# A change to a kernel

A Trainium2 kernel in Tile for eight cores. Each change is traced through the code before it is run; then its result is given, and at the end why.

## The inputs

From the reference program:

~~~python
kernel_name = 'mk_vit_tower_postln_d1_tok_img1024_r4_1adfb1'
~~~

The reference program's inputs, by name, type and shape, before any split over the cores:

~~~text
x: bfloat16 [64, 3, 96, 96]
L0_tok_ln1_g: bfloat16 [768]
L0_tok_ln1_b: bfloat16 [768]
L0_tok_W_proj: bfloat16 [768, 256]
L0_tok_b_proj: bfloat16 [256]
L0_tok_ln2_g: bfloat16 [256]
L0_tok_ln2_b: bfloat16 [256]
L0_tok_cls_token: bfloat16 [1, 1, 256]
L0_tok_pos_emb: bfloat16 [1, 37, 256]
L0_attn_Wq: bfloat16 [256, 256]
L0_attn_bq: bfloat16 [256]
L0_attn_Wk: bfloat16 [256, 256]
L0_attn_bk: bfloat16 [256]
L0_attn_Wv: bfloat16 [256, 256]
L0_attn_bv: bfloat16 [256]
L0_attn_Wo: bfloat16 [256, 256]
L0_attn_bo: bfloat16 [256]
L0_ffn_W_qkv: bfloat16 [256, 768]
L0_ffn_b_qkv: bfloat16 [768]
L0_ffn_W_gate: bfloat16 [256, 8]
L0_ffn_b_gate: bfloat16 [8]
L0_ffn_W_experts: bfloat16 [8, 256, 256]
L0_ffn_b_experts: bfloat16 [8, 256]
~~~

## The kernel

This version passes the check below. Lines that stand in the diff are not repeated here, as marked.

~~~python
import numpy as np
import ml_dtypes
import concourse.bass as bass
import concourse.tile as tile
from concourse import mybir
BF = mybir.dt.bfloat16
F32 = mybir.dt.float32
ALU = mybir.AluOpType
# ... lines 9 to 14 stand in the diff
    c = np.zeros((128, 128 + 5 * 74), np.float32)
    c[:, :128] = np.eye(128)
    for u, base in enumerate((0, 64)):
        for j in range(37):
            c[base + j, 128 + (2 * u) * 74 + j] = 1.0
            c[base + j, 128 + (2 * u + 1) * 74 + 37 + j] = 1.0
    for j in range(74):
        c[j % 37, 128 + 4 * 74 + j] = 1.0
        c[37 + (j % 37 == 0), 128 + 4 * 74 + j] = 1.0
    return c.astype(ml_dtypes.bfloat16)
def kernel(tc, ins, outs):
    nc = tc.nc
    out = outs[0]
    V, S, P, T, Y = nc.vector, nc.scalar, nc.gpsimd, nc.tensor, nc.sync
    cst_d = nc.inline_tensor(_consts(), "cst_tab")
    from contextlib import ExitStack
    es = ExitStack()
    with es:
        W = es.enter_context(tc.sbuf_pool(name="wts", bufs=1))
        wk = es.enter_context(tc.sbuf_pool(name="work", bufs=2))
# ... lines 35 to 44 stand in the diff
        b1 = W.tile([128, 6], BF, name="b1")
        cst = W.tile([128, 128 + 370], BF, name="cst")
        x = ins["x"]
        ones = W.tile([128, 128], BF, name="ones")
        V.memset(ones[:], 1.0)
        warm = W.tile([128, 512], BF, name="warm")
        V.memset(warm[:], 0.0)
        wb = bank(1)
        for _ in range(NWARM):
            T.matmul(wb[:], ones[:], warm[:], start=True, stop=True)
        GB = W.tile([128, 6, 96], BF, name="GB")
        V.memset(GB[:], 0.0)
        xv = x[:, :, :, :].rearrange("(q b) c (h ph) w -> q (b c h) (ph w)", q=2, ph=16)
        Y.dma_start(out=X3[:, 0, :], in_=xv[0])
        S.dma_start(out=cst[:], in_=cst_d[:, :])
        S.dma_start(out=Wr[:].rearrange("p f c e -> p f (c e)"),
                    in_=ins["L0_tok_W_proj"][:, :].rearrange("(f p c) e -> p f (c e)", f=2, c=3))
        S.preload_act_table_set("natural_log_exp_and_others")
        Y.dma_start(out=g1[:].rearrange("p (f c) -> p f c", f=2),
                    in_=ins["L0_tok_ln1_g"][:].rearrange("(f p c) -> p f c", f=2, c=3), allow_slow_non_contiguous=True)
        Y.dma_start(out=X3[:, 1, :], in_=xv[1])
        Y.dma_start(out=b1[:].rearrange("p (f c) -> p f c", f=2),
                    in_=ins["L0_tok_ln1_b"][:].rearrange("(f p c) -> p f c", f=2, c=3), allow_slow_non_contiguous=True)
        ident = cst[:, 0:128]
        sel = [cst[:, 128 + 74 * i:128 + 74 * (i + 1)] for i in range(4)]
        araw = []
        for n in ("Wq", "Wk", "Wv", "Wo"):
            t = W.tile([128, 2, 256], BF, name="raw" + n)
            Y.dma_start(out=t[:], in_=ins["L0_attn_" + n][:, :].rearrange("(o p) i -> p o i", p=128))
            araw.append(t)
        ROWS = W.tile([128, 4, 256], BF, name="ROWS")
        V.memset(ROWS[:], 0.0)
        bprow, bqrow, bq2row, borow = [ROWS[:, i, :] for i in range(4)]
        bgrow = W.tile([128, 8], BF, name="bgrow")
        V.memset(bgrow[:], 0.0)
        BE = W.tile([128, 256], BF, name="BE")
        V.memset(BE[:], 0.0)
        GPr = W.tile([39, 512], BF, name="GPr")
        V.memset(GPr[:], 0.0)
        P.dma_start(out=bprow[0:1], in_=ins["L0_tok_b_proj"][:].unsqueeze(0))
        P.dma_start(out=GPr[37:38, 0:256], in_=ins["L0_tok_ln2_g"][:].unsqueeze(0))
        P.dma_start(out=GPr[0:37, 256:512], in_=ins["L0_tok_pos_emb"][0])
        P.dma_start(out=GPr[37:38, 256:512], in_=ins["L0_tok_ln2_b"][:].unsqueeze(0))
        P.dma_start(out=GPr[38:39, 256:512], in_=ins["L0_tok_cls_token"][0])
        Y.dma_start(out=bqrow[0:1], in_=ins["L0_attn_bq"][:].unsqueeze(0))
        Y.dma_start(out=borow[0:1], in_=ins["L0_attn_bo"][:].unsqueeze(0))
        bvc = W.tile([128, 2], BF, name="bvc")
        Y.dma_start(out=bvc[:], in_=ins["L0_attn_bv"][:].rearrange("(o p) -> p o", p=128), allow_slow_non_contiguous=True)
        Wf = W.tile([128, 2, 768], BF, name="Wf")
        Y.dma_start(out=Wf[:], in_=ins["L0_ffn_W_qkv"][:, :].rearrange("(o p) i -> p o i", p=128))
        Y.dma_start(out=bq2row[0:1], in_=ins["L0_ffn_b_qkv"][0:256].unsqueeze(0))
        Wg = W.tile([128, 2, 8], BF, name="Wg")
        Y.dma_start(out=Wg[:], in_=ins["L0_ffn_W_gate"][:, :].rearrange("(o p) i -> p o i", p=128), allow_slow_non_contiguous=True)
        Y.dma_start(out=bgrow[0:1], in_=ins["L0_ffn_b_gate"][:].unsqueeze(0))
        Y.dma_start(out=BE[0:8, :], in_=ins["L0_ffn_b_experts"][:, :])
        Y.dma_start(out=BE[8:9, :], in_=ins["L0_ffn_b_qkv"][512:768].unsqueeze(0))
        We = W.tile([128, 8, 2, 256], BF, name="We")
        for e in range(0, 8, 2):
            Y.dma_start(out=We[:, e:e + 2].rearrange("p e o f -> p (e o) f"),
                        in_=ins["L0_ffn_W_experts"][e:e + 2].rearrange("e (o p) f -> p (e o) f", p=128))
        XT = [W.tile([128, 6, 2, 74], BF, name=f"XT{q}") for q in range(2)]
        for q in range(2):
            V.memset(XT[q][:, :, :, 0:74:37], 0.0)
        eps5 = W.tile([128, 1], F32, name="eps5")
        V.memset(eps5[:], 1e-5)
        R = W.tile([96, 4, 74], BF, name="R")
        P.memset(R[64:96], 1.0)
        e32 = W.tile([96, 96], BF, name="e32")
        P.memset(e32[:], 0.0)
        P.memset(e32[0:1, 32:33], 1.0)
        e32c = W.tile([96, 1], BF, name="e32c")
        P.memset(e32c[:], 0.0)
        P.memset(e32c[32:33, :], 1.0)
        g1f = W.tile([128, 6], F32, name="g1f")
        P.tensor_copy(g1f[:], g1[:])
        P.tensor_scalar(GB[:, :, 0:1], g1[:].unsqueeze(2), -1.0, None, op0=ALU.mult)
        P.tensor_copy(GB[:, :, 32:33], b1[:].unsqueeze(2))
        WqM = W.tile([128, 2, 4, 128], BF, name="WqM")
        P.memset(WqM[:], 0.0)
        def mask_cols(dst, par):
            return dst.rearrange("p (f two) (g r) -> p f two g r", two=2, r=32)[:, :, par, :, par * 16:par * 16 + 16]
        def head_cols(src, par):
            return src.rearrange("p (f g r) -> p f g r", f=2, r=32)[:, :, :, par * 16:par * 16 + 16]
        Wr6 = Wr[:].rearrange("p f c e -> p (f c) e")
        vps, epsvs = [None, None], [None, None]
        Wp = W.tile([128, 6, 256], BF, name="Wp")
        CB = W.tile([96, 256], BF, name="CB")
        Xw = [W.tile([72, 6, 256], BF, name=f"Xw{q}") for q in range(2)]
        SQ = [W.tile([128, 6, 148], BF, name=f"sq{q}") for q in range(2)]
        XF = [t[:].rearrange("p j u t -> p j (u t)") for t in XT]
        def x_windows(q):
            V.tensor_copy(Xw[q][:].rearrange("p w (a r) -> p w a r", a=16), X3[:, q, :].rearrange("p (a w r) -> p w a r", a=16, w=6))
        def x_transpose(q):
            tiles = []
            for f in range(2):
                t = bank(q)
                tb = t[:, 0:216].bitcast(BF)
                for w in range(6):
                    T.transpose(tb[:, w * 72:(w + 1) * 72], Xw[q][:, w, f * 128:(f + 1) * 128], ident[0:72, 0:72])
                tiles.append(tb)
            return tiles
        def x_evac(q, tiles):
            for f in range(2):
                src_ = tiles[f].rearrange("p (w b c h) -> p c b h w", w=6, b=4, c=3)
                dst_ = XT[q][:, 3 * f:3 * f + 3].rearrange("p c u (b t) -> p c (u b) t", b=2)[:, :, :, 1:37].rearrange("p c b (h w) -> p c b h w", w=6)
                (V.tensor_copy, S.copy)[f](dst_, src_)
            xa, sa = XF[q], SQ[q]
            V.tensor_tensor(sa[:, 0:3], xa[:, 0:3], xa[:, 0:3], op=ALU.mult)
            S.square(sa[:, 3:6], xa[:, 3:6])
        def x_sums(q):
            sp = bank(q)
            for k in range(2):
                for j in range(6):
                    T.matmul(sp[0:64, k * 148:(k + 1) * 148], ones[:, 0:64], (XF[q], SQ[q])[k][:, j, :],
                             start=(j == 0), stop=(j == 5))
            return sp
        def x_stats(q, sp):
            Rq = R[:, 2 * q:2 * q + 2, :].rearrange("p a b -> p (a b)")
            m2 = wk.tile([64, 148], F32, name="m2")
            S.activation(m2[:], sp[0:64, 0:148], ACT.Square, scale=1.0 / 768)
            V.tensor_scalar(Rq[0:32], sp[0:32, 0:148], 1.0 / 768, None, op0=ALU.mult)
            var = wk.tile([64, 148], F32, name="var")
            V.scalar_tensor_tensor(var[:], sp[0:64, 148:296], 1.0 / 768, m2[:], op0=ALU.mult, op1=ALU.subtract)
            lnv = wk.tile([64, 148], F32, name="lnv")
            S.activation(lnv[32:64], var[32:64], ACT.Ln, bias=eps5[32:64])
            S.activation(Rq[32:64], lnv[32:64], ACT.Exp, scale=0.5)
        def x_proj(q):
            vps[q] = vp = bank(q)
            for pr in range(2):
                for j in range(6):
                    T.matmul(vp[0:74, pr * 256:(pr + 1) * 256], XT[q][:, j, pr, :], Wp[:, j, :], start=(j == 0 and pr == 0), stop=False)
        def x_bias(q):
            vp = vps[q]
            for pr in range(2):
                T.matmul(vp[0:74, pr * 256:(pr + 1) * 256], R[:, 2 * q + pr, :], CB[:], start=False, stop=(pr == 1))
            stp = bank(q)
            for u in range(2):
                T.matmul(stp[0:74, u:u + 1], R[:, 2 * q + u, :], e32c[:], start=True, stop=True)
# ... lines 183 to 225 stand in the diff
            P.memset(t[:], 0.0)
            for par in range(2):
                P.tensor_copy(mask_cols(t[:], par), head_cols(src, par))
            BQ.append(t)
        Wq2M = W.tile([128, 2, 4, 128], BF, name="Wq2M")
        P.memset(Wq2M[:], 0.0)
# ... lines 232 to 267 stand in the diff
            for u in range(2):
# ... lines 269 to 287 stand in the diff
                self.li, self.xT, self.wq, self.wk, self.wv, self.bq = li, xT, wq, wk_, wv, bq
                self.V = W.tile([128, 4, 16, 17], BF, name=f"V{li}")
                P.memset(self.V[:, :, :, 16:17], 1.0)
                self.Pt = []
                for q in range(2):
# ... lines 293 to 443 stand in the diff
            eq = every[:, q].rearrange("p r a e -> p r (a e)")
            with tc.collective(replica_groups=[list(range(8))], shared_outs=[eq], sems=1) as cc:
                (recv,) = cc.sems
                inc = cc.remote_dma_broadcast_einops(eq, fin[:, 2 * q:2 * q + 2].rearrange("p a e -> p (a e)"),
                                                     remote_sem=recv, repeat="R p f -> S p R f")
# ... lines 449 to 454 stand in the diff
~~~

## The check

Each version is built for the chip and then run in the instruction-level simulator with its race detector on. The run must end, and the outputs must be finite and agree with the reference within bounds. A version can fail by a data race, a semaphore race, a deadlock, NaN or inf, wrong values, a read of memory that it has not written, or a refusal by the build. The simulator fills memory that was never written with NaN and refuses most reads of bytes that still belong to an earlier tile. Tile gives a tile its slot at its first write; tiles of one tag take their slots in the order in which the code first writes them, while other ready work may be reordered; a deadlock over slots is found when the kernel is built.

## Change 1, to the kernel above

~~~diff
--- before.py
+++ after.py
@@ -9,6 +9,7 @@
 ACT = mybir.ActivationFunctionType
 AX = mybir.AxisListType
 NWARM = 6
+LAG = 3.0
 def input_shard_spec():
     return {"x": (("core_a", "core_b", "hbm"), None, None, None)}
 def _consts():
@@ -35,10 +36,6 @@
         ps = es.enter_context(tc.psum_pool(name="ps", bufs=4))
         def bank(q):
             return ps.tile([128, 512], F32, name=f"ps{q}", tag=f"ps{q}", bufs=4)
-        def fill(q, dep, n):
-            b = bank(q)
-            for _ in range(n):
-                T.matmul(b[:, 0:dep.free_size()], ones[:], dep, start=True, stop=True)
         X3 = W.tile([72, 2, 1536], BF, name="X3")
         Wr = W.tile([128, 2, 3, 256], BF, name="Wr")
         g1 = W.tile([128, 6], BF, name="g1")
@@ -183,43 +180,14 @@
             epsv = wk.tile([74, 2], F32, name="epsv")
             S.activation(epsv[:], stp[0:74, 0:2], ACT.Square, scale=float(np.sqrt(1e-5)))
             epsvs[q] = epsv
-        ET = mybir.EngineType
-        with tc.manual_schedule(engines={ET.PE, ET.DVE, ET.Activation}):
-            x_windows(0)
-            t0 = x_transpose(0)
-            x_windows(1)
-            x_evac(0, t0)
-            t1 = x_transpose(1)
-            sp0 = x_sums(0)
-            x_evac(1, t1)
-            cb = bank(1)
-            T.matmul(cb[0:96, 0:256], e32[:], bprow[0:96], start=True, stop=False)
-            for j in range(6):
-                V.tensor_scalar(Wp[:, j, :], Wr6[:, j, :], g1f[:, j:j + 1], None, op0=ALU.mult)
-                T.matmul(cb[0:96, 0:256], GB[:, j, :], Wr6[:, j, :], start=False, stop=(j == 5))
-            x_stats(0, sp0)
-            S.copy(CB[:], cb[0:96, 0:256])
-            x_proj(0)
-            x_bias(0)
-            sp1 = x_sums(1)
-            x_stats(1, sp1)
-            x_proj(1)
-            x_bias(1)
         WkT = W.tile([128, 2, 256], BF, name="WkT")
         WvT = W.tile([128, 2, 256], BF, name="WvT")
         WoT = W.tile([128, 2, 256], BF, name="WoT")
-        for wi in range(4):
-            pt = bank(wi % 2)
-            ptb = pt[:, 0:256].bitcast(BF).rearrange("p (i o) -> p i o", i=2)
-            for it in range(2):
-                for o in range(2):
-                    T.transpose(ptb[:, it, o * 128:(o + 1) * 128], araw[wi][:, o, it * 128:(it + 1) * 128], ident)
-            if wi == 0:
-                for it in range(2):
-                    for par in range(2):
-                        S.copy(mask_cols(WqM[:, it], par), head_cols(ptb[:, it], par))
-            else:
-                S.copy([None, WkT, WvT, WoT][wi][:], ptb)
+        GP = W.tile([74, 512], BF, name="GP")
+        G2, PB = GP[:, 0:256], GP[:, 256:512]
+        boB = W.tile([74, 256], BF, name="boB")
+        bvb = W.tile([128, 2, 74], BF, name="bvb")
+        P.tensor_copy(bvb[:], bvc[:].unsqueeze(2).broadcast_to([128, 2, 74]))
         BQ = []
         for li, src in enumerate((bqrow, bq2row)):
             t = W.tile([128, 4, 128], BF, name=f"BQ{li}")
@@ -232,36 +200,56 @@
         for it in range(2):
             for par in range(2):
                 P.tensor_copy(mask_cols(Wq2M[:, it], par), head_cols(Wf[:, it, 0:256], par))
-        gp = bank(1)
-        T.matmul(gp[0:74, :], cst[0:39, 424:498], GPr[:], start=True, stop=True)
-        GP = W.tile([74, 512], BF, name="GP")
-        S.copy(GP[:], gp[0:74, :])
-        G2, PB = GP[:, 0:256], GP[:, 256:512]
-        pb = bank(0)
-        bvb = W.tile([128, 2, 74], BF, name="bvb")
-        P.tensor_copy(bvb[:], bvc[:].unsqueeze(2).broadcast_to([128, 2, 74]))
-        for it in range(2):
-            T.matmul(pb[0:74, 0:256], bvb[:, it, :], WoT[:, it, :], start=(it == 0), stop=False)
-        T.matmul(pb[0:74, 0:256], ones[:, 0:74], borow[:], start=False, stop=True)
-        boB = W.tile([74, 256], BF, name="boB")
-        S.copy(boB[:], pb[0:74, 0:256])
-        def ln(dst, src, eps):
-            st = wk.tile([74, 2, 6], F32, name="st", bufs=4)
-            mv = wk.tile([74, 2, 2], F32, name="mv", bufs=4)
-            for u in range(2):
-                V.bn_stats(st[:, u], src[:, u])
-            for u in range(2):
-                V.bn_aggr(mv[:, u], st[:, u])
-            l = wk.tile([74, 2], F32, name="l", bufs=4)
-            rs = wk.tile([74, 2], F32, name="rs", bufs=4)
-            if eps is None:
-                S.activation(l[:], mv[:, :, 1], ACT.Ln, bias=eps5[0:74])
+        ones2 = W.tile([128, 148], BF, name="ones2")
+        P.memset(ones2[:], 1.0)
+        def prep_w(wi, q):
+            pt = bank(q)
+            ptb = pt[:, 0:256].bitcast(BF).rearrange("p (i o) -> p i o", i=2)
+            for it in range(2):
+                for o in range(2):
+                    T.transpose(ptb[:, it, o * 128:(o + 1) * 128], araw[wi][:, o, it * 128:(it + 1) * 128], ident)
+            if wi == 0:
+                for it in range(2):
+                    for par in range(2):
+                        S.copy(mask_cols(WqM[:, it], par), head_cols(ptb[:, it], par))
             else:
-                V.tensor_tensor(l[:], mv[:, :, 1], eps, op=ALU.add)
-                S.activation(l[:], l[:], ACT.Ln)
-            S.activation(rs[:], l[:], ACT.Exp, scale=-0.5)
-            for u in range(2):
-                V.tensor_scalar(dst[:, u], src[:, u], mv[:, u, 0:1], rs[:, u:u + 1], op0=ALU.subtract, op1=ALU.mult)
+                S.copy([None, WkT, WvT, WoT][wi][:], ptb)
+        def prep_gp(q):
+            gp = bank(q)
+            T.matmul(gp[0:74, :], cst[0:39, 424:498], GPr[:], start=True, stop=True)
+            S.copy(GP[:], gp[0:74, :])
+        def prep_bo(q):
+            pb = bank(q)
+            for it in range(2):
+                T.matmul(pb[0:74, 0:256], bvb[:, it, :], WoT[:, it, :], start=(it == 0), stop=False)
+            T.matmul(pb[0:74, 0:256], ones[:, 0:74], borow[:], start=False, stop=True)
+            S.copy(boB[:], pb[0:74, 0:256])
+        class LN:
+            def __init__(self, dst, src, eps):
+                self.dst, self.src, self.eps = dst, src, eps
+            def stats(self):
+                st = wk.tile([74, 2, 6], F32, name="st", bufs=4)
+                self.mv = wk.tile([74, 2, 2], F32, name="mv", bufs=4)
+                for u in range(2):
+                    V.bn_stats(st[:, u], self.src[:, u])
+                for u in range(2):
+                    V.bn_aggr(self.mv[:, u], st[:, u])
+            def rstd(self):
+                mv = self.mv
+                l = wk.tile([74, 2], F32, name="l", bufs=4)
+                self.rs = rs = wk.tile([74, 2], F32, name="rs", bufs=4)
+                if self.eps is None:
+                    S.activation(l[:], mv[:, :, 1], ACT.Ln, bias=eps5[0:74])
+                else:
+                    V.tensor_tensor(l[:], mv[:, :, 1], self.eps, op=ALU.add)
+                    S.activation(l[:], l[:], ACT.Ln)
+                S.activation(rs[:], l[:], ACT.Exp, scale=-0.5)
+            def apply(self):
+                rs, mv = self.rs, self.mv
+                nm = wk.tile([74, 1], F32, name="nmr", bufs=4)
+                V.scalar_tensor_tensor(nm[:], mv[:, 1, 0:1], -1.0, rs[:, 1:2], op0=ALU.mult, op1=ALU.mult)
+                V.tensor_scalar(self.dst[:, 0], self.src[:, 0], mv[:, 0, 0:1], rs[:, 0:1], op0=ALU.subtract, op1=ALU.mult)
+                S.activation(self.dst[:, 1], self.src[:, 1], ACT.Identity, scale=rs[:, 1:2], bias=nm[:])
         def transpose_to(dst, src, q):
             t = bank(q)
             tb = t[:, 0:148].bitcast(BF).rearrange("p (u f q) -> p u f q", u=2, f=2)
@@ -269,19 +257,15 @@
                 for ft in range(2):
                     T.transpose(tb[:, u, ft, :], src[:, u, ft * 128:(ft + 1) * 128], ident[0:74, 0:74])
             S.copy(dst, tb)
-        def rows(t, u):
-            return t[0:74, u * 256:(u + 1) * 256]
+        def pairs(t):
+            return t[0:74].rearrange("p (u e) -> p u e", u=2)
         h_tm = W.tile([74, 4, 256], BF, name="h_tm")
         hres = W.tile([74, 4, 256], BF, name="hres")
         hT = W.tile([128, 4, 2, 74], BF, name="hT")
-        for q in range(2):
-            zn = wk.tile([74, 2, 256], BF, name="zn")
-            ln(zn[:], vps[q][0:74].rearrange("p (u e) -> p u e", u=2), epsvs[q][:])
-            hq = h_tm[:, 2 * q:2 * q + 2, :]
-            V.tensor_tensor(zn[:], zn[:], G2.unsqueeze(1).broadcast_to([74, 2, 256]), op=ALU.mult)
-            V.tensor_tensor(hq, zn[:], PB.unsqueeze(1).broadcast_to([74, 2, 256]), op=ALU.add)
-            P.tensor_tensor(hres[:, 2 * q:2 * q + 2, :], hq, boB[:].unsqueeze(1).broadcast_to([74, 2, 256]), op=ALU.add)
-            transpose_to(hT[:, 2 * q:2 * q + 2], hq, q)
+        h2 = W.tile([74, 4, 256], BF, name="h2")
+        h2T = W.tile([128, 4, 2, 74], BF, name="h2T")
+        fin = W.tile([74, 4, 256], BF, name="fin")
+        RZ = [W.tile([128, 2, 2, 16], F32, name=f"RZ{q}") for q in range(2)]
         PAD = 32
         class Attn:
             def __init__(self, li, xT, wq, wk_, wv, bq):
@@ -293,151 +277,201 @@
                     t = W.tile([128, 1184 + PAD], BF, name=f"Pt{li}{q}")
                     P.memset(t[:, 1184:], 1.0)
                     self.Pt.append(t)
+                self.QK = [W.tile([128, 6, 2, 74], BF, name=f"QK{li}{q}") for q in range(2)]
                 self.A = [[W.tile([128, 256], BF, name=f"A{li}{q}{a}") for a in range(2)] for q in range(2)]
-            def scores(self, q):
-                QK = W.tile([128, 6, 2, 74], BF, name=f"QK{self.li}{q}")
+                self.sb = [None, None]
+            def qk(self, q, half):
                 xq = self.xT[:, 2 * q:2 * q + 2]
-                for half in range(2):
-                    qk = bank(q)
-                    for k, s in enumerate(((0, 1, 4), (2, 3, 5))[half]):
-                        o_ = qk[:, k * 148:(k + 1) * 148].rearrange("p (u c) -> p u c", u=2)
-                        if s < 4:
-                            T.matmul(qk[:, k * 148:(k + 1) * 148], self.bq[:, s, :], ones2[:], start=True, stop=False)
-                        for it in range(2):
-                            w_ = self.wq[:, it, s, :] if s < 4 else self.wk[:, it, (s - 4) * 128:(s - 3) * 128]
-                            T.matmul(o_, w_, xq[:, :, it, :], start=(it == 0 and s >= 4), stop=(it == 1))
-                    (V.tensor_copy if half == 0 else S.copy)(
-                        QK[:, 3 * half:3 * half + 3].rearrange("p s u c -> p (s u c)"), qk[:, 0:444])
-                vp_ = bank(q)
-                for u in range(2):
+                t = bank(q)
+                for k in range(3):
+                    o_ = t[:, k * 148:(k + 1) * 148].rearrange("p (u c) -> p u c", u=2)
+                    s = 2 * half + k
+                    if k < 2:
+                        T.matmul(t[:, k * 148:(k + 1) * 148], self.bq[:, s, :], ones2[:], start=True, stop=False)
                     for it in range(2):
-                        T.matmul(vp_[0:64, u * 256:(u + 1) * 256], xq[:, u, it, 0:64], self.wv[:, it, :], start=(it == 0), stop=(it == 1))
+                        w_ = self.wq[:, it, s, :] if k < 2 else self.wk[:, it, half * 128:(half + 1) * 128]
+                        T.matmul(o_, w_, xq[:, :, it, :], start=(it == 0 and k == 2), stop=(it == 1))
+                (S.copy, V.tensor_copy)[half](self.QK[q][:, 3 * half:3 * half + 3].rearrange("p s u c -> p (s u c)"), t[:, 0:444])
+            def v(self, q):
+                xq = self.xT[:, 2 * q:2 * q + 2]
+                t = bank(q)
+                for u in range(2):
                     for it in range(2):
-                        T.matmul(vp_[64:101, u * 256:(u + 1) * 256], xq[:, u, it, 37:74], self.wv[:, it, :], start=(it == 0), stop=(it == 1))
-                V.tensor_copy(self.V[0:101, 2 * q:2 * q + 2, :, 0:16], vp_[0:101].rearrange("p (u h d) -> p u h d", u=2, h=16))
+                        T.matmul(t[0:64, u * 256:(u + 1) * 256], xq[:, u, it, 0:64], self.wv[:, it, :], start=(it == 0), stop=(it == 1))
+                    for it in range(2):
+                        T.matmul(t[64:101, u * 256:(u + 1) * 256], xq[:, u, it, 37:74], self.wv[:, it, :], start=(it == 0), stop=(it == 1))
+                S.copy(self.V[0:101, 2 * q:2 * q + 2, :, 0:16], t[0:101].rearrange("p (u h d) -> p u h d", u=2, h=16))
+            def scores(self, q, ft, D=None):
+                if ft == 0:
+                    self.sb[q] = [bank(q) for _ in range(4)]
+                sb, QK, last = self.sb[q], self.QK[q], D is None
+                for i_ in (range(3), range(3, 4)):
+                    for u, i in [(u, i) for u in range(2) for i in i_]:
+                        r = slice(32 * i, 32 * i + 32)
+                        c = slice((u * 2 + ft) * 74, (u * 2 + ft) * 74 + 74)
+                        T.matmul(sb[i][0:64, c], QK[r, 3 * ft + 2, u, 0:64],
+                                 QK[r, 3 * ft:3 * ft + 2, u, 0:37], start=True, stop=last, tile_position=(32 * i, 0))
+                        if not last:
+                            T.matmul(sb[i][0:64, c], ones[0:37, 0:64], D[i][0:37, c], start=False, stop=True, tile_position=(0, 0))
+                        T.matmul(sb[i][64:101, c], QK[r, 3 * ft + 2, u, 37:74],
+                                 QK[r, 3 * ft:3 * ft + 2, u, 37:74], start=True, stop=last, tile_position=(32 * i, 64))
+                        if not last:
+                            T.matmul(sb[i][64:101, c], ones[64:101, 0:37], D[i][64:101, c], start=False, stop=True, tile_position=(64, 64))
+            def exps(self, q):
+                for i in range(4):
+                    S.activation(self.Pt[q][0:101, i * 296:(i + 1) * 296], self.sb[q][i][0:101, 0:296], ACT.Exp, scale=0.25)
+            def row_max(self, q):
+                QK, D = self.QK[q], []
                 sb = [bank(q) for _ in range(4)]
-                for ft in range(2):
-                    for u in range(2):
-                        for i in range(4):
-                            r = slice(32 * i, 32 * i + 32)
-                            c0 = (u * 2 + ft) * 74
-                            T.matmul(sb[i][0:64, c0:c0 + 74], QK[r, 3 * ft + 2, u, 0:64],
-                                     QK[r, 3 * ft:3 * ft + 2, u, 0:37], start=True, stop=True, tile_position=(32 * i, 0))
-                            T.matmul(sb[i][64:101, c0:c0 + 74], QK[r, 3 * ft + 2, u, 37:74],
-                                     QK[r, 3 * ft:3 * ft + 2, u, 37:74], start=True, stop=True, tile_position=(32 * i, 64))
+                idq = wk.tile([128, 37], BF, name="idq", bufs=1)
+                V.tensor_tensor(idq[:], ident[:, 0:37], ident[:, 64:101], op=ALU.add)
                 for i in range(4):
-                    S.activation(self.Pt[q][0:101, i * 296:(i + 1) * 296], sb[i][0:101, 0:296], ACT.Exp, scale=0.25)
+                    r = slice(32 * i, 32 * i + 32)
+                    for g in range(8):
+                        u, ft, par = g // 4, (g // 2) % 2, g % 2
+                        T.matmul(sb[i][0:64, g * 37:(g + 1) * 37], QK[r, 3 * ft + par, u, 0:64],
+                                 QK[r, 3 * ft + 2, u, 0:37], start=True, stop=True, tile_position=(32 * i, 0))
+                        T.matmul(sb[i][64:101, g * 37:(g + 1) * 37], QK[r, 3 * ft + par, u, 37:74],
+                                 QK[r, 3 * ft + 2, u, 37:74], start=True, stop=True, tile_position=(32 * i, 64))
+                    mx = wk.tile([128, 8], F32, name="mx")
+                    V.tensor_reduce(mx[0:101], sb[i][0:101, 0:296].rearrange("p (g k) -> p g k", g=8), axis=AX.X, op=ALU.max)
+                    V.tensor_scalar(mx[0:101], mx[0:101], -1.0, None, op0=ALU.mult)
+                    d = wk.tile([128, 296], BF, name=f"D{i}", bufs=1)
+                    V.tensor_tensor(d[0:101].rearrange("p (g k) -> p g k", g=8), mx[0:101].unsqueeze(2).broadcast_to([101, 8, 37]),
+                                    idq[0:101].unsqueeze(1).broadcast_to([101, 8, 37]), op=ALU.mult)
+                    D.append(d)
+                return D
             def pv(self, q):
                 Pt = self.Pt[q]
-                bk = [bank(q), bank(q)]
-                for h in range(16):
-                    for ab in range(2):
-                        kb = 64 * ab
-                        for u in range(2):
-                            M = 64 if u == 0 else 37
-                            ft, i, par = h // 8, (h % 8) // 2, h % 2
-                            off = i * 296 + (u * 2 + ft) * 74 + par * 37
-                            T.matmul(bk[ab][64 * u:64 * u + M, h * 17:h * 17 + 17], Pt[kb:kb + 37, off:off + M],
-                                     self.V[kb:kb + 37, 2 * q + u, h, :], start=True, stop=True, tile_position=(kb, 64 * u))
+                self.bk = bk = [bank(q), bank(q)]
+                for i in range(4):
+                    for ft in range(2):
+                        for par in range(2):
+                            h = 8 * ft + 2 * i + par
+                            for ab in range(2):
+                                for u in range(2):
+                                    kb, M = 64 * ab, (64, 37)[u]
+                                    off = i * 296 + (u * 2 + ft) * 74 + par * 37
+                                    T.matmul(bk[ab][64 * u:64 * u + M, h * 17:h * 17 + 17], Pt[kb:kb + 37, off:off + M],
+                                             self.V[kb:kb + 37, 2 * q + u, h, :], start=True, stop=True, tile_position=(kb, 64 * u))
+            def norm(self, q):
                 for ab in range(2):
-                    ov = bk[ab][:, 0:272].rearrange("p (h d) -> p h d", h=16)
-                    rz = wk.tile([128, 16], F32, name="rz", bufs=4)
-                    V.reciprocal(rz[0:101], ov[0:101, :, 16])
+                    ov = self.bk[ab][:, 0:272].rearrange("p (h d) -> p h d", h=16)
+                    rz = RZ[q][0:101, self.li, ab]
+                    V.reciprocal(rz, ov[0:101, :, 16])
                     V.tensor_tensor(self.A[q][ab][0:101, :].rearrange("p (h d) -> p h d", h=16), ov[0:101, :, 0:16],
-                                    rz[0:101].unsqueeze(2).broadcast_to([101, 16, 16]), op=ALU.mult)
-        ones2 = W.tile([128, 148], BF, name="ones2")
-        P.memset(ones2[:], 1.0)
+                                    rz.unsqueeze(2).broadcast_to([101, 16, 16]), op=ALU.mult)
         at1 = Attn(0, hT, WqM, WkT, WvT, BQ[0])
-        h2 = W.tile([74, 4, 256], BF, name="h2")
-        h2T = W.tile([128, 4, 2, 74], BF, name="h2T")
         at2 = Attn(1, h2T, Wq2M, Wf[:, :, 256:512], Wf[:, :, 512:768], BQ[1])
-        def proj(q):
-            A = at1.A[q]
-            t = bank(q)
-            tv = t[:, 0:296].rearrange("p (u f q) -> p u f q", u=2, f=2)
-            for u in range(2):
-                for ft in range(2):
-                    for ab in range(2):
-                        T.matmul(tv[:, u, ft, :], A[ab][0:101, ft * 128:(ft + 1) * 128], sel[2 * u + ab][0:101], start=(ab == 0), stop=(ab == 1))
-            aT = wk.tile([128, 2, 2, 74], BF, name="aT")
-            S.copy(aT[:], tv)
-            r_ = bank(q)
-            for u in range(2):
-                T.matmul(rows(r_, u), ident[0:74, 0:74], hres[:, 2 * q + u, :], start=True, stop=False)
-                for it in range(2):
-                    T.matmul(rows(r_, u), aT[:, u, it, :], WoT[:, it, :], start=False, stop=(it == 1))
-            h2q = h2[:, 2 * q:2 * q + 2, :]
-            ln(h2q, r_[0:74].rearrange("p (u e) -> p u e", u=2), None)
-            transpose_to(h2T[:, 2 * q:2 * q + 2], h2q, q)
-        def gate(q):
-            lg = bank(q)
-            m8 = wk.tile([74, 2, 8], F32, name="m8")
-            nm = wk.tile([74, 2], F32, name="nm")
-            ex = wk.tile([74, 2, 8], F32, name="ex")
-            sm = wk.tile([74, 2], F32, name="sm")
-            em = wk.tile([74, 2, 8], F32, name="em")
-            lv = lg[0:74, 0:16].rearrange("p (u e) -> p u e", u=2)
-            for u in range(2):
-                for it in range(2):
-                    T.matmul(lv[:, u], h2T[:, 2 * q + u, it, :], Wg[:, it, :], start=(it == 0), stop=False)
-                T.matmul(lv[:, u], ones[:, 0:74], bgrow[:], start=False, stop=True)
-            for u in range(2):
-                V.max(m8[:, u], lv[:, u])
-            V.tensor_scalar(nm[:], m8[:, :, 0], -1.0, None, op0=ALU.mult)
-            for u in range(2):
-                S.activation(ex[:, u], lv[:, u], ACT.Exp, bias=nm[:, u:u + 1], accum_out=sm[:, u:u + 1])
-            V.reciprocal(sm[:], sm[:])
-            for u in range(2):
-                V.scalar_tensor_tensor(em[:, u], lv[:, u], m8[:, u, 1:2], ex[:, u], op0=ALU.is_ge, op1=ALU.mult)
-            C = wk.tile([74, 2, 128], BF, name="C")
-            P.memset(C[:], 0.0)
-            P.memset(C[:, :, 8:9], 1.0)
-            for u in range(2):
-                V.tensor_scalar(C[:, u, 0:8], em[:, u], sm[:, u:u + 1], None, op0=ALU.mult)
-            xs = W.tile([128, 2, 8, 2, 74], BF, name=f"xs{q}")
-            Cb = W.tile([128, 2, 9, 74], BF, name=f"Cb{q}")
-            for u in range(2):
-                cbp = [bank(q), bank(q)]
+        Cs = [W.tile([74, 2, 128], BF, name=f"C{q}") for q in range(2)]
+        for q in range(2):
+            P.memset(Cs[q][:], 0.0)
+            P.memset(Cs[q][:, :, 8:9], 1.0)
+        class Stream:
+            def __init__(self, q):
+                self.q = q
+                self.sl = slice(2 * q, 2 * q + 2)
+                self.zn = W.tile([74, 2, 256], BF, name=f"zn{q}")
+                self.xs = W.tile([128, 2, 8, 2, 74], BF, name=f"xs{q}")
+                self.Cb = W.tile([128, 2, 9, 74], BF, name=f"Cb{q}")
+                self.flag = W.tile([1, 1], mybir.dt.int32, name=f"flag{q}")
+            def e_stats(self):
+                self.ln = LN(self.zn[:], pairs(vps[self.q]), epsvs[self.q][:])
+                self.ln.stats()
+            def ln_rstd(self):
+                self.ln.rstd()
+            def ln_apply(self):
+                self.ln.apply()
+            def e_h(self):
+                zn, hq = self.zn, h_tm[:, self.sl, :]
+                V.tensor_tensor(zn[:], zn[:], G2.unsqueeze(1).broadcast_to([74, 2, 256]), op=ALU.mult)
+                V.tensor_tensor(hq, zn[:], PB.unsqueeze(1).broadcast_to([74, 2, 256]), op=ALU.add)
+                P.tensor_tensor(hres[:, self.sl, :], hq, boB[:].unsqueeze(1).broadcast_to([74, 2, 256]), op=ALU.add)
+            def e_T(self):
+                transpose_to(hT[:, self.sl], h_tm[:, self.sl, :], self.q)
+            def sel_T(self):
+                q, A = self.q, at1.A[self.q]
+                t = bank(q)
+                tv = t[:, 0:296].rearrange("p (u f q) -> p u f q", u=2, f=2)
+                for u in range(2):
+                    for ft in range(2):
+                        for ab in range(2):
+                            T.matmul(tv[:, u, ft, :], A[ab][0:101, ft * 128:(ft + 1) * 128], sel[2 * u + ab][0:101], start=(ab == 0), stop=(ab == 1))
+                self.aT = wk.tile([128, 2, 2, 74], BF, name="aT")
+                S.copy(self.aT[:], tv)
+            def res(self):
+                self.r_ = bank(self.q)
+                for u in range(2):
+                    T.matmul(pairs(self.r_)[:, u], ident[0:74, 0:74], hres[:, 2 * self.q + u, :], start=(u == 0), stop=False)
+            def wo(self):
+                for u in range(2):
+                    for it in range(2):
+                        T.matmul(pairs(self.r_)[:, u], self.aT[:, u, it, :], WoT[:, it, :], start=False, stop=(u + it == 2))
+                self.ln = LN(h2[:, self.sl, :], pairs(self.r_), None)
+            def ln_stats(self):
+                self.ln.stats()
+            def h2_T(self):
+                transpose_to(h2T[:, self.sl], h2[:, self.sl, :], self.q)
+            def g_logits(self):
+                q = self.q
+                lg = bank(q)
+                self.lv = lg[0:74, 0:16].rearrange("p (u e) -> p u e", u=2)
+                for u in range(2):
+                    for it in range(2):
+                        T.matmul(self.lv[:, u], h2T[:, 2 * q + u, it, :], Wg[:, it, :], start=(it == 0), stop=False)
+                    T.matmul(self.lv[:, u], ones[:, 0:74], bgrow[:], start=False, stop=True)
+            def g_soft(self):
+                lv = self.lv
+                m8 = wk.tile([74, 2, 8], F32, name="m8")
+                nm = wk.tile([74, 2], F32, name="nm")
+                ex = wk.tile([74, 2, 8], F32, name="ex")
+                sm = wk.tile([74, 2], F32, name="sm")
+                em = wk.tile([74, 2, 8], F32, name="em")
+                for u in range(2):
+                    V.max(m8[:, u], lv[:, u])
+                V.tensor_scalar(nm[:], m8[:, :, 0], -1.0, None, op0=ALU.mult)
+                for u in range(2):
+                    S.activation(ex[:, u], lv[:, u], ACT.Exp, bias=nm[:, u:u + 1], accum_out=sm[:, u:u + 1])
+                self.m8, self.ex, self.sm, self.em = m8, ex, sm, em
+            def g_comb(self):
+                lv, m8, ex, sm, em = self.lv, self.m8, self.ex, self.sm, self.em
+                V.reciprocal(sm[:], sm[:])
+                for u in range(2):
+                    V.scalar_tensor_tensor(em[:, u], lv[:, u], m8[:, u, 1:2], ex[:, u], op0=ALU.is_ge, op1=ALU.mult)
+                for u in range(2):
+                    V.tensor_scalar(Cs[self.q][:, u, 0:8], em[:, u], sm[:, u:u + 1], None, op0=ALU.mult)
+            def g_bcast(self, u):
+                C = Cs[self.q]
+                cbp = [bank(self.q), bank(self.q)]
                 for e in range(9):
                     w_ = C[:, u, e:e + 1].broadcast_to([74, 128]) if e < 8 else C[:, u]
                     T.matmul(cbp[e // 5][:, (e % 5) * 74:(e % 5 + 1) * 74], w_, ident[0:74, 0:74], start=True, stop=True)
-                S.copy(Cb[:, u, 0:5], cbp[0][:, 0:370].rearrange("p (e c) -> p e c", e=5))
-                S.copy(Cb[:, u, 5:9], cbp[1][:, 0:296].rearrange("p (e c) -> p e c", e=4))
-                V.tensor_tensor(xs[:, u], Cb[:, u, 0:8].unsqueeze(2).broadcast_to([128, 8, 2, 74]),
-                                h2T[:, 2 * q + u].unsqueeze(1).broadcast_to([128, 8, 2, 74]), op=ALU.mult)
-            return Cb, xs
-        fin = W.tile([74, 4, 256], BF, name="fin")
-        def moe(q, Cb, xs):
-            xo = wk.tile([128, 2, 2, 74], BF, name="xo")
-            fm = [bank(q), bank(q)]
-            for ft in range(2):
+                S.copy(self.Cb[:, u, 0:5], cbp[0][:, 0:370].rearrange("p (e c) -> p e c", e=5))
+                S.copy(self.Cb[:, u, 5:9], cbp[1][:, 0:296].rearrange("p (e c) -> p e c", e=4))
+            def g_xs(self, u):
+                V.tensor_tensor(self.xs[:, u], self.Cb[:, u, 0:8].unsqueeze(2).broadcast_to([128, 8, 2, 74]),
+                                h2T[:, 2 * self.q + u].unsqueeze(1).broadcast_to([128, 8, 2, 74]), op=ALU.mult)
+            def moe(self, ft):
+                q = self.q
+                if ft == 0:
+                    self.xo = wk.tile([128, 2, 2, 74], BF, name="xo")
                 fs = slice(ft * 128, (ft + 1) * 128)
-                T.matmul(fm[ft][:, 0:148], BE[:, fs], Cb[:, :, 8, :], start=True, stop=False)
+                fm = bank(q)
+                T.matmul(fm[:, 0:148], BE[:, fs], self.Cb[:, :, 8, :], start=True, stop=False)
                 for e in range(8):
                     for it in range(2):
-                        T.matmul(fm[ft][:, 0:148], We[:, e, it, fs], xs[:, :, e, it, :], start=False, stop=False)
+                        T.matmul(fm[:, 0:148], We[:, e, it, fs], self.xs[:, :, e, it, :], start=False, stop=False)
                 for u in range(2):
                     for ab in range(2):
-                        T.matmul(fm[ft][:, u * 74:(u + 1) * 74], at2.A[q][ab][0:101, fs], sel[2 * u + ab][0:101], start=False, stop=(u + ab == 2))
-                V.tensor_tensor(xo[:, :, ft, :], fm[ft][:, 0:148].rearrange("p (u t) -> p u t", u=2), h2T[:, 2 * q:2 * q + 2, ft, :], op=ALU.add)
-            r_ = bank(q)
-            rb = r_[0:74, 0:256].bitcast(BF).rearrange("p (u e) -> p u e", u=2)
-            for u in range(2):
-                for ft in range(2):
-                    T.transpose(rb[:, u, ft * 128:(ft + 1) * 128], xo[:, u, ft, :], ident)
-            ln(fin[:, 2 * q:2 * q + 2], rb, None)
-        for q in range(2):
-            at1.scores(q)
-        for q in range(2):
-            at1.pv(q)
-        for q in range(2):
-            proj(q)
-        gx = []
-        for q in range(2):
-            at2.scores(q)
-            gx.append(gate(q))
-        for q in range(2):
-            at2.pv(q)
+                        T.matmul(fm[:, u * 74:(u + 1) * 74], at2.A[q][ab][0:101, fs], sel[2 * u + ab][0:101], start=False, stop=(u + ab == 2))
+                V.tensor_tensor(self.xo[:, :, ft, :], fm[:, 0:148].rearrange("p (u t) -> p u t", u=2), h2T[:, self.sl, ft, :], op=ALU.add)
+            def o_T(self):
+                r_ = bank(self.q)
+                rb = r_[0:74, 0:256].bitcast(BF).rearrange("p (u e) -> p u e", u=2)
+                for u in range(2):
+                    for ft in range(2):
+                        T.transpose(rb[:, u, ft * 128:(ft + 1) * 128], self.xo[:, u, ft, :], ident)
+                self.ln = LN(fin[:, self.sl], rb, None)
         every = W.tile([74, 2, 8, 2, 256], BF, name="every")
         ov = out[:, :, :].rearrange("(r a two) t e -> a (two t) r e", r=8, two=2)
         def gather(q):
@@ -449,6 +483,72 @@
                 cc.wait_inc(recv, inc, acquire=[eq])
             for u in range(2):
                 (Y, S)[u].dma_start(out=ov[2 * q + u], in_=every[:, q, :, u])
-        for q in range(2):
-            moe(q, *gx[q])
-            gather(q)
+        ET = mybir.EngineType
+        st = [Stream(q) for q in range(2)]
+        def steps(q, t):
+            s = st[q]
+            L = []
+            def add(dt, fn, *a):
+                L.append((t + dt, q, fn, a))
+            add(0.0, s.e_stats)
+            add(1.0, s.ln_rstd)
+            add(1.7, s.ln_apply)
+            add(2.4, s.e_h)
+            add(3.2, s.e_T)
+            for a, b in ((at1, 4.1), (at2, 14.4)):
+                add(b, a.qk, q, 0)
+                add(b + 0.6, a.v, q)
+                add(b + 1.1, a.qk, q, 1)
+                add(b + 1.5, a.scores, q, 0)
+                add(b + 1.9, a.scores, q, 1)
+                add(b + 2.4, a.exps, q)
+                add(b + 3.0, a.pv, q)
+                add(b + 4.4, a.norm, q)
+            add(8.4, s.res)
+            add(9.5, s.sel_T)
+            add(10.4, s.wo)
+            add(11.2, s.ln_stats)
+            add(12.2, s.ln_rstd)
+            add(12.9, s.ln_apply)
+            add(13.5, s.h2_T)
+            add(14.5, s.g_logits)
+            add(15.1, s.g_soft)
+            add(15.9, s.g_comb)
+            add(18.0, s.g_bcast, 0)
+            add(18.1, s.g_bcast, 1)
+            add(19.2, s.g_xs, 0)
+            add(19.5, s.g_xs, 1)
+            add(20.5, s.moe, 0)
+            add(20.6, s.moe, 1)
+            add(22.9, s.o_T)
+            add(23.5, s.ln_stats)
+            add(24.5, s.ln_rstd)
+            add(25.2, s.ln_apply)
+            add(25.8, gather, q)
+            return L
+        with tc.manual_schedule(engines={ET.PE, ET.DVE, ET.Activation}):
+            x_windows(0)
+            t0 = x_transpose(0)
+            x_evac(0, t0)
+            x_windows(1)
+            sp0 = x_sums(0)
+            t1 = x_transpose(1)
+            x_evac(1, t1)
+            cb = bank(1)
+            T.matmul(cb[0:96, 0:256], e32[:], bprow[0:96], start=True, stop=False)
+            x_stats(0, sp0)
+            for j in range(6):
+                V.tensor_scalar(Wp[:, j, :], Wr6[:, j, :], g1f[:, j:j + 1], None, op0=ALU.mult)
+                T.matmul(cb[0:96, 0:256], GB[:, j, :], Wr6[:, j, :], start=False, stop=(j == 5))
+            S.copy(CB[:], cb[0:96, 0:256])
+            x_proj(0)
+            x_bias(0)
+            prep_gp(1)
+            sp1 = x_sums(1)
+            x_stats(1, sp1)
+            x_proj(1)
+            x_bias(1)
+            L = steps(0, 0.0) + steps(1, LAG)
+            L += [(1.2, 0, prep_w, (0, 0)), (1.8, 0, prep_w, (1, 0)), (3.3, 0, prep_w, (2, 0)), (5.0, 0, prep_w, (3, 1)), (5.2, 0, prep_bo, (1,))]
+            for _, _, fn, a in sorted(L, key=lambda x: x[0]):
+                fn(*a)
~~~

### Trace

1. The hunks, in the diff's order.
   - `LAG = 3.0` is added, and `fill` is removed.
   - The early `tc.manual_schedule` block and the four-weight transpose loop move out. `GP`, `boB` and `bvb` are now only declared at that point, with `bvb` filled by Pool.
   - `ones2` moves up. `prep_w`, `prep_gp` and `prep_bo` become functions holding the matmuls and the ACT copies into `WqM/WkT/WvT/WoT`, `GP` and `boB`. `ln` becomes class `LN`.
   - `rows` becomes `pairs`. The loop that made `h_tm`, `hres` and `hT` goes. `h2`, `h2T`, `fin` and `RZ` are declared here.
   - `Attn` is split into `qk`, `v`, `scores`, `exps`, `row_max`, `pv` and `norm`. `proj`, `gate` and `moe` become `Stream` methods, and `Cs` tiles replace `C`.
   - At the end, `steps` gives each method a time. One manual schedule for PE, DVE and Activation runs the x phase, then calls the list sorted by time.
   - The PSUM tags stay `ps0` and `ps1`, four banks each.

2. The order of calls. `sorted(L, key=lambda x: x[0])` is stable, so the calls run by time.
   - Stream 0 opens with e_stats 0.0, ln_rstd 1.0, prep_w(0,0) 1.2, ln_apply 1.7, prep_w(1,0) 1.8, e_h 2.4, e_T 3.2 and prep_w(2,0) 3.3.
   - Stream 1 opens with e_stats 3.0, ln_rstd 4.0, ln_apply 4.7, e_h 5.4 and e_T 6.2.
   - The remaining prep calls are prep_w(3,1) at 5.0 and prep_bo(1) at 5.2.

3. Weights: is each written before its first read? `WqM` is written at 1.2, `WkT` at 1.8 and `WvT` at 3.3. Their first readers are `at1.qk` at 4.1 and `at1.v` at 4.7. `WoT` is written at 5.0; `prep_bo` reads it at 5.2 and `wo` at 10.4. `WqM` is also zeroed by Pool earlier in the code. All four are in order.

4. `GP`: `e_h` reads `G2` and `PB` at 2.4. `prep_gp(1)` stands in the x phase, before the sorted list, and ends with `S.copy(GP[:], gp[0:74, :])`. It is written first, under that name.

5. `boB`: who writes it before the first read? The tile is only declared by `boB = W.tile([74, 256], BF, name="boB")`. Its one writer is `S.copy(boB[:], pb[0:74, 0:256])` inside `prep_bo`, and the list calls that once, at 5.2. The reader is in `e_h`: `P.tensor_tensor(hres[:, self.sl, :], hq, boB[:].unsqueeze(1).broadcast_to([74, 2, 256]), op=ALU.add)`.
   - Stream 1 calls `e_h` at 3.0 + 2.4 = 5.4, after 5.2, so it is served.
   - Stream 0 calls it at 2.4, which is 2.8 units before `prep_bo`, so its Pool add is emitted before any write of `boB`.

6. Could dependency tracking turn that order round? Dependencies come from the access history in code order. At stream 0's add the history of `boB` is empty, so the add waits on no write; the later ACT copy becomes a write after that read. Pool is not among the manual engines, but reordering of ready work keeps such an edge, so the read stays ahead of the write. In the old code the copy to `boB` stood above the loop with the `hres` add; moving it into `prep_bo` lost that. The pool `W` has one buffer and the name `boB` is its own, so no earlier tile under that name left data. The add therefore reads 74 × 256 bf16 elements that were never written.

7. What would follow if that read were let through? `hres` quarters 0 and 1 enter `res` as the matmul's moving operand, then `r_`, `LN` and `h2`. NaN would go to the outputs, but the read itself comes earlier.

8. PSUM slots on `ps0`: can five live tiles block? 14.4 + 1.5 ties with 15.9, and the stable sort puts `at2.scores(0, 0)` before `g_comb`. `lg` is then still live and four score banks are asked for, five in all with four slots. `scores` writes i = 0, 1, 2 before i = 3. One bank waits for `g_comb` on DVE. `g_comb` needs `lg`, `m8` and the ACT results of `g_soft` at 15.1, none of which follow the waiting matmul. DVE reaches it, so the wait ends.

9. Slots around `g_bcast`: pv at 17.4 holds two banks until norm at 18.8; `g_bcast(0)` takes the other two at 18.0, and its two `S.copy` lines free them for `g_bcast(1)` at 18.1. From a free pool this does not wait for norm. At 8.4 to 9.5 the two pv banks, `r_` and `sel_T` make four, which fits.

10. PSUM accumulation in `res` and `wo`. `res` has `start=(u == 0)` only, so u = 1 finds its bits cleared in that bank and overwrites, as the Trainium skill's PSUM page allows for groups in disjoint columns. `wo` then adds with no start, and only the last matmul has stop. `x_proj` uses the same form. This gives the intended sums.

11. Operand legality. `LN.apply` sends u = 1 to ACT with `scale=rs[:, 1:2], bias=nm[:]`, both [74, 1] fp32 in SBUF. `nm` is -mean·rstd, so the result equals the DVE form. `Cs`, `ones2` and the `Pt` tails are filled by Pool before their readers. The Pool add in `e_h` has only SBUF operands. `row_max` is never called, since `scores` is always added with D left as None.

12. Weighing. The bank waits of steps 8 and 9 come to an end on the printed order, and the new arithmetic holds. Step 5's read is certain on every schedule: stream 0's `e_h` at 2.4 uses `boB` before its only writer at 5.2 is even emitted. The forecast is a read of memory never written, met early in stream 0 and before any NaN can reach an output; a builder that objects to a tile read with no write would only meet the same fault sooner.

Verdict before the run: it reads memory that it has not written, or goes out of bounds (chance of passing: 4 in 100).

### Result

The version read memory that it had not written, or went out of bounds.

~~~text
concourse.bass_interp.WorkerFailure: Worker process crashed during simulation: 1 (exit code 1), 2 (exit code 1), 3 (exit code 1), 4 (exit code 1), 5 (exit code 1), 6 (exit code 1), 7 (exit code 1), 8 (exit code 1)
Worker 1 raised RuntimeError: Attempt to read data for sbuf tensor boB_196 (id: 44) accessed memory that's uninitialized
(The other workers' errors are in this exception's `raised`, and on stderr.)
~~~

## Trying a fix

Step 5 found this fault: the message's `boB_196` is the `boB` that stream 0's Pool add reads at 2.4, while `prep_bo` fills it at 5.2. A repair can put `prep_bo`, and the `WoT` copy it needs, before 2.4; retiming those two entries touches one line.

~~~diff
--- before.py
+++ after.py
@@ -550,5 +550,5 @@
             x_bias(1)
             L = steps(0, 0.0) + steps(1, LAG)
-            L += [(1.2, 0, prep_w, (0, 0)), (1.8, 0, prep_w, (1, 0)), (3.3, 0, prep_w, (2, 0)), (5.0, 0, prep_w, (3, 1)), (5.2, 0, prep_bo, (1,))]
+            L += [(1.2, 0, prep_w, (0, 0)), (1.8, 0, prep_w, (1, 0)), (3.3, 0, prep_w, (2, 0)), (2.0, 0, prep_w, (3, 1)), (2.2, 0, prep_bo, (1,))]
             for _, _, fn, a in sorted(L, key=lambda x: x[0]):
                 fn(*a)
~~~

`WoT` is now written at 2.0, `boB` at 2.2, and both `e_h` calls follow, so each Pool add depends on the copy. On `ps1` the moved calls meet `vps[1]` and at most `stp`, which the `epsv` activation frees: four banks suffice. The remaining risk is a fault hidden behind this one, such as the five-bank moment at 15.9 or the collective inside the manual schedule; both look sound on the printed order. Chance of passing: 85 in 100.

The patched version passed the check.

The run confirms that with `WoT` copied at 2.0 and `boB` at 2.2 the check passes; the patched version was not run on a chip. The patch cures the fault, since stream 0's add now has a write to wait for. It gives up the later places of `prep_w(3, 1)` and `prep_bo` on PE and Activation. The Pool add could instead have become its own step, for stream 0 between 5.2 and `res` at 8.4.

## Why change 1 failed

The deciding rule is the check's, stated in its description: a version can fail by a read of memory that it has not written, as stream 0's `tensor_tensor` add reads `boB` here. A read recorded before any write of its tile has nothing to wait on, and a later write can only be ordered behind it. Before the change `S.copy(boB[:], pb[0:74, 0:256])` stood above the loop that read it. A chip would be harmed as well, by the code's order alone: stream 0's residual would add whatever bytes lay in that SBUF instead of the bias that `prep_bo` builds (not run).

The trace in hindsight. The forecast was right. Step 5 decided it, and step 6 closed the question of reordering; both hold. The patched version passes with the `res`/`wo` accumulation of step 10 and the ACT form of step 11 unchanged, and with the `ps0` calls of steps 8 and 9 at their old times, so those doubts are settled for the simulator. Step 9's words "From a free pool this does not wait for norm" rest on how slots are handed out, which the code does not print. Step 7's NaN path was not run.

To carry over. When straight-line setup code is turned into functions called from a time-sorted list, compare for each buffer the writer's time with the earliest reader's time over all streams, counting readers on engines outside the manual schedule.
